# A change to a kernel

A Trainium2 kernel in Tile. Each change is traced through the code before it is run; then its result is given, and at the end why.

## The inputs

From the reference program:

~~~python
kernel_name = 'mk_conv_seq_d4_conv_nchw384_7ef116'
~~~

The reference program's inputs, by name, type and shape:

~~~text
x: float32 [8, 384, 32, 32]
L0_conv_norm_w: float32 [384]
L0_conv_in_proj_w: float32 [768, 384]
L0_conv_conv1d_w: float32 [384, 4]
L0_conv_conv1d_b: float32 [384]
L0_conv_x_proj_w: float32 [56, 384]
L0_conv_dt_proj_w: float32 [384, 24]
L0_conv_dt_proj_b: float32 [384]
L0_conv_A_log: float32 [384, 16]
L0_conv_D_param: float32 [384]
L0_conv_out_proj_w: float32 [384, 384]
L0_conv_scale_mod: float32 [1]
L0_conv_dw_w: float32 [384, 3, 3]
L0_conv_dw_b: float32 [384]
L0_conv_res_scale: float32 [1]
L1_conv_bn1_w: float32 [384]
L1_conv_bn1_b: float32 [384]
L1_conv_bn1_m: float32 [384]
L1_conv_bn1_v: float32 [384]
L1_conv_cw1: float32 [384, 384]
L1_conv_cb1: float32 [384]
L1_conv_dw: float32 [384, 1, 3, 3]
L1_conv_db: float32 [384]
L1_conv_bn2_w: float32 [384]
L1_conv_bn2_b: float32 [384]
L1_conv_bn2_m: float32 [384]
L1_conv_bn2_v: float32 [384]
L1_conv_cw2: float32 [384, 384]
L1_conv_cb2: float32 [384]
L1_conv_qkv_w: float32 [1152, 384]
L1_conv_proj_w: float32 [384, 384]
L1_conv_proj_b: float32 [384]
L1_conv_ln_w: float32 [384]
L1_conv_ln_b: float32 [384]
L1_conv_mlp_w1: float32 [384, 1536]
L1_conv_mlp_b1: float32 [1536]
L1_conv_mlp_w2: float32 [1536, 384]
L1_conv_mlp_b2: float32 [384]
L2_conv_w_lk: float32 [384, 1, 13, 13]
L2_conv_w_b0: float32 [384, 1, 5, 5]
L2_conv_w_b1: float32 [384, 1, 7, 7]
L2_conv_w_b2: float32 [384, 1, 7, 7]
L2_conv_w_b3: float32 [384, 1, 3, 3]
L2_conv_w_b4: float32 [384, 1, 3, 3]
L2_conv_w_b5: float32 [384, 1, 3, 3]
L2_conv_bn_gamma: float32 [7, 384]
L2_conv_bn_beta: float32 [7, 384]
L2_conv_bn_mean: float32 [7, 384]
L2_conv_bn_var: float32 [7, 384]
L3_conv_pw_w: float32 [384, 384]
L3_conv_pw_g: float32 [384]
L3_conv_pw_b: float32 [384]
L3_conv_pw_m: float32 [384]
L3_conv_pw_v: float32 [384]
L3_conv_dwk_w: float32 [384, 1, 13, 13]
L3_conv_dwk_g: float32 [384]
L3_conv_dwk_b: float32 [384]
L3_conv_dwk_m: float32 [384]
L3_conv_dwk_v: float32 [384]
L3_conv_dw1_w: float32 [384]
L3_conv_dw1_g: float32 [384]
L3_conv_dw1_b: float32 [384]
L3_conv_dw1_m: float32 [384]
L3_conv_dw1_v: float32 [384]
~~~

## The kernel

This version passes the check below. Parts that the changes do not touch are left out, as marked.

~~~python
from contextlib import ExitStack
import concourse.bass as bass
import concourse.tile as tile
from concourse import mybir
from concourse._compat import with_exitstack
from concourse.masks import make_identity
FP = mybir.dt.float32
AF = mybir.ActivationFunctionType
ALU = mybir.AluOpType
PSUM = bass.MemoryType.PSUM
DRAM = bass.MemoryType.DRAM
P = 128
C = 384
NC = C // P
H = 32
W = 32
L = H * W
HALF = 512
NST = 16
DTR = 24
PR = 96
NPR = C // PR
FF = 4 * C
NF = FF // P
KS = 13
KP = KS + 1
TG = 2 * H - 1
EPS5 = 1e-5
EPS6 = 1e-6
NG = C // 32
NR = NST // 4
SEG = HALF + 1
IMG = (H + 2) * (W + 2)
N_A6, N_T2, N_S2, N_W, N_IM = 7, 11, 3, 4, 6
TP = H * (KP // 2)
PADW = KS - 1
HIMG = H // 2 * (W + 2)
UL = L + 6
_BN = ["bn1", "bn2", "pw", "dwk", "dw1"] + [f"l2_{j}" for j in range(7)]
NBN = len(_BN)
_COLS = (
# ... lines 42 to 46 left out
COL = {name: i for i, name in enumerate(_COLS)}
_L2K = [(13, 1), (5, 1), (7, 1), (7, 2), (3, 3), (3, 4), (3, 5)]
def _span(s, n):
    return max(0, -s), min(n, n - s)
# ... lines 51 to 80 left out
):
    nc = tc.nc
    B = x.shape[0]
    BW = B * W
    const = ctx.enter_context(tc.tile_pool(name="const", bufs=1))
    dram = ctx.enter_context(tc.tile_pool(name="dram", bufs=1, space=DRAM))
    xv = x.rearrange("b (c p) h w -> b p c (h w)", p=P)
    RL = PADW + B * (W + PADW)
    x2_d = dram.tile([C, H, RL], FP, tag="x2_d", name="x2_d")
    y2_d = dram.tile([C, H, B, W], FP, tag="y2_d", name="y2_d")
    xp_d = dram.tile([C, H, RL], FP, tag="xp_d", name="xp_d")
    g2_d = dram.tile([C, 2, TG, KP // 2], FP, tag="g2_d", name="g2_d")
    g3_d = dram.tile([C, 2, TG, KP // 2], FP, tag="g3_d", name="g3_d")
    tp2_d = dram.tile([C // 2, P, TP], FP, tag="tp2_d", name="tp2_d")
    tp3_d = dram.tile([C // 2, P, TP], FP, tag="tp3_d", name="tp3_d")
    bias_d = dram.tile([C], FP, tag="bias_d", name="bias_d")
    biasq_d = dram.tile([4, C // 4], FP, tag="biasq_d", name="biasq_d")
    ident = const.tile([P, P], FP, tag="ident", name="ident")
    make_identity(nc, ident)
    mean_w = const.tile([P, P], FP, tag="mean_w", name="mean_w")
    nc.vector.memset(mean_w, 1.0 / C)
    eps5 = const.tile([P, 1], FP, tag="eps5", name="eps5")
    nc.vector.memset(eps5, EPS5)
    eps6 = const.tile([P, 1], FP, tag="eps6", name="eps6")
    nc.vector.memset(eps6, EPS6)
    half = const.tile([P, 1], FP, tag="half", name="half")
    nc.vector.memset(half, 0.5)
    minus1 = const.tile([P, 1], FP, tag="minus1", name="minus1")
    nc.vector.memset(minus1, -1.0)
    one = const.tile([P, 1], FP, tag="one", name="one")
    nc.vector.memset(one, 1.0)
    pk = const.tile([P, NC, len(_COLS)], FP, tag="pk", name="pk")
    nc.sync.dma_start(pk, pack.rearrange("(c p) v -> p c v", p=P))
    def vec(name, c):
        return pk[:, c, COL[name] : COL[name] + 1]
    bn_s = const.tile([P, NC, NBN], FP, tag="bn_s", name="bn_s")
    bn_t = const.tile([P, NC, NBN], FP, tag="bn_t", name="bn_t")
# ... lines 118 to 122 left out
    def bns(name, c):
        i = _BN.index(name)
        return bn_s[:, c, i : i + 1]
    def bnt(name, c):
        i = _BN.index(name)
        return bn_t[:, c, i : i + 1]
    rs = const.tile([P, 1], FP, tag="rs", name="rs")
    nc.sync.dma_start(rs, res_scale.partition_broadcast(P))
    rsm = const.tile([P, 1], FP, tag="rsm", name="rsm")
    nc.sync.dma_start(rsm, scale_mod.partition_broadcast(P))
    nc.vector.tensor_mul(rsm, rsm, rs)
    bias2 = const.tile([P, NC, 1], FP, tag="bias2", name="bias2")
    def kernels(small, large):
        off = H - 1 - KS // 2
        def merge(g, src, k, d, scale, first):
            lo = KS // 2 - d * (k // 2)
            step = 2 if d % 2 else 1
# ... lines 140 to 151 left out
        def column(t, n, name):
            return t[:, :n].rearrange("p (q i t) -> p q i t", q=2, i=TG)
        bias3 = const.tile([P, NC, 1], FP, tag="bias3", name="bias3")
        dlt = const.tile([P, NC, 1], FP, tag="dlt", name="dlt")
# ... lines 156 to 192 left out
        NP = 24
        for g_d, t_d in ((g2_d, tp2_d), (g3_d, tp3_d)):
            for at in range(0, C // 2, NP):
                for q in range(2):
                    for e in range(2):
# ... lines 198 to 201 left out
                        )
                        lo = 2 * H * q + H * e
                        nc.gpsimd.dma_start(t_d[at : at + NP, lo : lo + H, :], win)
                    yield 2
    _layers01(tc, nc, B, xv, x2_d, dram, ident, mean_w, eps5, eps6, one, half, minus1, vec, bns, bnt,
              rs, rsm, inproj_t, xproj_t, dtproj_t, outproj_t, taps1, taps3, taps3b, sel, alog,
              cw1_t, cw2_t, qkv_t, proj_t, w1, w2, headmask, mask8, mask8_t, kernels)
    NQ = C // 4
    GB = 4
    XL = RL - PADW // 2 - 6
    with tc.tile_pool(name="cw", bufs=1) as cwp, tc.tile_pool(name="cx", bufs=2) as cxp, tc.tile_pool(
        name="cps", bufs=6, space=PSUM
    ) as cps:
        toep = []
        for i in range(3):
            t = cwp.tile([P, GB, 2, H, KP // 2], FP, tag=f"toep{i}", name=f"toep{i}")
            nc.gpsimd.memset(t, 0.0)
            toep.append(t)
        xos = []
        for i in range(3):
            t = cwp.tile([P, NC, 2, RL], FP, tag=f"xo{i}", name=f"xo{i}")
            nc.gpsimd.memset(t, 0.0)
            xos.append(t)
        pwt = cwp.tile([P, NC, C], FP, tag="pwt", name="pwt")
        nc.scalar.dma_start(pwt, pw_t.rearrange("(k p) o -> p k o", p=P))
        gbias = cwp.tile([P, NQ], FP, tag="gbias", name="gbias")
        for q in range(4):
            nc.scalar.dma_start(gbias[q * H : (q + 1) * H, :], biasq_d[q, :].partition_broadcast(H))
        pbias = cwp.tile([P, NC, 1], FP, tag="pbias", name="pbias")
        for m in range(NC):
            ps = cps.tile([P, HALF], FP, tag="cv", name=f"pb_{m}")
            for k in range(NC):
                nc.tensor.matmul(
                    ps[:, 0:1], pwt[:, k, m * P : (m + 1) * P], bias2[:, k, :],
                    start=(k == 0), stop=(k == NC - 1),
# ... lines 237 to 239 left out
            )
            nc.vector.tensor_add(pbias[:, m, :], pbias[:, m, :], bias2[:, m, :])
        def conv(t_d, src_d, tag, put):
            xt = tp = None
            for g in range(NQ):
                if g % GB == 0:
                    xt = cxp.tile([P, 2 * GB, XL], FP, tag="xt", name=f"xt_{tag}_{g}")
                    for q in range(2):
                        src = bass.AP(
                            src_d.tensor, src_d[4 * g, 0, PADW - KS // 2 + q].offset,
                            [[RL, 2 * H], [2 * H * RL, 2 * GB], [1, XL]],
                        )
                        nc.gpsimd.dma_start(xt[2 * H * q : 2 * H * (q + 1)], src)
                ps = cps.tile([P, HALF], FP, tag="cv", name=f"cv_{tag}_{g}")
                if g % (GB // 2) == 0:
                    tp = toep[g // (GB // 2) % len(toep)]
                    for q in range(2):
                        for e in range(2):
                            lo = 2 * H * q + H * e
                            (nc.scalar if e else nc.sync).dma_start(
                                tp[lo : lo + H, :, e].rearrange("p g j t -> p g (j t)"),
                                t_d[2 * g : 2 * g + GB, lo : lo + H, :].rearrange("g p n -> p g n"),
                            )
                for t in range(KP // 2):
                    for e in range(2):
                        row = xt[:, 2 * (g % GB) + e, 2 * t : 2 * t + B * (W + PADW) - PADW]
                        rhs = bass.AP(
                            row.tensor, row.offset, [row.ap[0], [W + PADW, B], [1, W]]
                        )
                        nc.tensor.matmul(
                            ps[2 * H * e : 2 * H * (e + 1), 0:BW], tp[:, 2 * (g % (GB // 2)) + e, :, :, t].rearrange("p c j -> p (c j)"), rhs,
                            start=(t == 0), stop=(t == KP // 2 - 1), skip_group_check=True,
                        )
                put(g, ps[:, 0:BW])
        y2v = y2_d.rearrange("(g q) h b w -> g (q h) (b w)", q=4)
        hold = {}
        def put2(g, ps):
            if g % GB == 0:
                hold["t"] = cxp.tile([P, GB, BW], FP, tag="yt", name=f"yt_{g}")
            if g % 2:
                nc.scalar.copy(hold["t"][:, g % GB, :], ps)
            else:
                nc.vector.tensor_copy(hold["t"][:, g % GB, :], ps)
            if g % GB == GB - 1:
                nc.gpsimd.dma_start(y2v[g - GB + 1 : g + 1].rearrange("g p n -> p g n"), hold["t"])
# ... lines 285 to 287 left out
        NB = 2 * BW
        for t in range(H // 2):
            yt = cxp.tile([P, NC, NB], FP, tag="yp", name=f"yp_{t}", bufs=3)
            nc.sync.dma_start(yt, yf[:, :, t * NB : (t + 1) * NB])
            xo = xos[t % 3]
            for m in range(NC):
                ps = cps.tile([P, HALF], FP, tag="cv", name=f"pw_{t}_{m}")
                for k in range(NC):
                    nc.tensor.matmul(
                        ps[:, 0:NB], pwt[:, k, m * P : (m + 1) * P], yt[:, k, :],
                        start=(k == 0), stop=(k == NC - 1),
                    )
                tm = cxp.tile([P, NB], FP, tag="tm", name=f"tm_{t}_{m}", bufs=3)
                nc.scalar.activation(
                    tm, ps[:, 0:NB], AF.Identity, bias=pbias[:, m, :], scale=bns("pw", m)
                )
                for r in range(2):
                    mid = xo[:, m, r, PADW:RL].rearrange("p (b w) -> p b w", w=W + PADW)[:, :, 0:W]
                    nc.vector.tensor_add(
                        mid, tm[:, r * BW : (r + 1) * BW].rearrange("p (b w) -> p b w", w=W),
                        yt[:, m, r * BW : (r + 1) * BW].rearrange("p (b w) -> p b w", w=W),
                    )
            nc.gpsimd.dma_start(xf[:, :, 2 * t : 2 * t + 2, :], xo)
        ov = out.rearrange("b c h w -> (c h) b w")
        def put3(g, ps):
            ot = cxp.tile([P, BW], FP, tag="ot", name=f"ot_{g}", bufs=3)
            nc.scalar.activation(ot, ps, AF.Gelu, bias=gbias[:, g : g + 1])
            nc.gpsimd.dma_start(
                ov[g * P : (g + 1) * P], ot.rearrange("p (b w) -> p b w", w=W)
            )
        conv(tp3_d, xp_d, "b", put3)
def _layers01(tc, nc, B, xv, x2_d, dram, ident, mean_w, eps5, eps6, one, half, minus1, vec, bns, bnt,
              rs, rsm, inproj_t, xproj_t, dtproj_t, outproj_t, taps1, taps3, taps3b, sel, alog,
              cw1_t, cw2_t, qkv_t, proj_t, w1, w2, headmask, mask8, mask8_t, kernels):
    with ExitStack() as ctx:
        wp = ctx.enter_context(tc.tile_pool(name="w0", bufs=1))
        sp = ctx.enter_context(tc.tile_pool(name="s0", bufs=2))
        accp = ctx.enter_context(tc.tile_pool(name="acc0", bufs=2, space=PSUM))
        psp = ctx.enter_context(tc.tile_pool(name="ps0", bufs=3, space=PSUM))
        def scratch(shape, name):
            return dram.tile(shape, FP, tag=name, name=name)
        x1_d = scratch([B, C, L], "x1_d")
        bc_d = scratch([B, 2, 2 * NST, L], "bc_d")
# ... lines 331 to 342 left out
        chunks = lambda t: t.rearrange("b (c p) l -> b p c l", p=P)
        x1v, zv, udv, yfv = chunks(x1_d), chunks(z_d), chunks(ud_d), chunks(yf_d)
        dlv = dl_d.rearrange("b d (c p) l -> b d p c l", p=P)
        vv = v_d.rearrange("b d (c p) l -> b d p c l", p=P)
        x2v = x2_d.rearrange("(c p) h r -> c p h r", p=P)
        def const(ap, shape, tag):
            t = wp.tile(shape, FP, tag=tag, name=tag)
            nc.scalar.dma_start(t, ap)
            return t
        wx = const(xproj_t.rearrange("(k p) e -> p k e", p=P), [P, NC, DTR + 2 * NST], "wx")
        wdt = const(dtproj_t, [DTR, C], "wdt")
        t1 = const(taps1, [P, 2 * NG, 32], "t1")
        selt = const(sel, [P, 32], "selt")
        neg_a = const(alog, [P, NG, NR], "neg_a")
        nc.scalar.activation(neg_a, neg_a, AF.Exp)
        nc.vector.tensor_scalar_mul(neg_a, neg_a, -1.0)
        mask = const(headmask, [PR, PR], "mask")
        m8 = const(mask8.rearrange("(k p) e -> p k e", p=P), [P, NC, 32], "m8")
        m8t = const(mask8_t, [32, C], "m8t")
        dgd = wp.tile([P, NC, P], FP, tag="dgd", name="dgd")
        for c in range(NC):
            nc.gpsimd.tensor_scalar_mul(dgd[:, c, :], ident, vec("D", c))
        zero = wp.tile([P, C + NC + 1], FP, tag="zero", name="zero")
        nc.gpsimd.memset(zero, 0.0)
        for i in range(2):
            for t, n in ((xn_d, IMG), (u_d, UL), (h_d, IMG)):
                pads = t[i].rearrange("(c p) i -> p c i", p=P)
                for c in range(NC):
                    for a in range(0, n, C):
                        e = min(n, a + C)
                        nc.gpsimd.dma_start(pads[:, c, a:e], zero[:, 0 : e - a])
        das = []
        for i in range(2):
            t = wp.tile([P, 4 * SEG + 1], FP, tag=f"da{i}", name=f"da{i}")
            nc.gpsimd.memset(t, 0.0)
            das.append(t)
        carry = wp.tile([P, NC * NR, 4], FP, tag="carry", name="carry")
        ones = wp.tile([P, 1], FP, tag="ones", name="ones")
        nc.vector.memset(ones, 1.0)
        def psum(name):
            return psp.tile([P, HALF], FP, tag="mm", name=name)
        def long_psum(name):
            return psp.tile([P, HALF], FP, tag="mo", name=name)
        def t2(name):
            return sp.tile([P, HALF], FP, tag="t2", name=name, bufs=N_T2)
        def s2(name):
            return sp.tile([P, HALF], FP, tag="s2", name=name, bufs=N_S2)
        def a6(name):
            return sp.tile([P, NC, HALF], FP, tag="a6", name=name, bufs=N_A6)
        def wtile(ap, name):
            t = sp.tile([P, NC, C], FP, tag="w", name=name, bufs=N_W)
            nc.gpsimd.dma_start(t, ap.rearrange("(k p) o -> p k o", p=P))
            return t
        def tapw(ap, name):
            t = sp.tile([P, NG * 3, 32], FP, tag="w", name=name, bufs=N_W)
            nc.gpsimd.dma_start(t[:96], ap)
            return t
        late = []
        def defer(n, fn):
            e = [n, fn]
            late.append(e)
            return e
        def force(e):
            if e in late:
                late.remove(e)
                e[1]()
        def tick(everything=False):
            for e in list(late):
                e[0] -= 1
                if e[0] < 0 or everything:
                    late.remove(e)
                    e[1]()
        def dense(ps, w, m, rhs):
            for k in range(NC):
                nc.tensor.matmul(
                    ps, w[:, k, m * P : (m + 1) * P], rhs[k] if isinstance(rhs, list) else rhs[:, k, :],
                    start=(k == 0), stop=(k == NC - 1),
                )
        def col32(ps, lhs, rhs, taps):
            for i in range(taps):
                for j in range(4):
                    nc.tensor.matmul(
                        ps[32 * j : 32 * j + 32, :], lhs(j, i), rhs(j, i),
                        start=(i == 0), stop=(i == taps - 1), skip_group_check=True,
                    )
        def rows(t):
            return t.rearrange("p (h w) -> p h w", w=W)
        def image6(name):
            t = sp.tile([P, NC, HIMG], FP, tag="a6", name=name, bufs=N_A6)
            v = t.rearrange("p c (h w) -> p c h w", w=W + 2)
            for e in (0, W + 1):
                nc.gpsimd.memset(v[:, :, :, e : e + 1], 0.0)
            return t, [v[:, c, :, 1 : W + 1] for c in range(NC)]
        def put_image(t_d, slot, h, t):
            v = t_d[slot].rearrange("(c p) i -> p c i", p=P)
            nc.gpsimd.dma_start(v[:, :, (W + 2) + HIMG * h : (W + 2) + HIMG * (h + 1)], t)
        def conv3(t_d, slot, h, c, taps, name):
            ims = []
            for j in range(4):
                im = sp.tile([P, 18 * (W + 2)], FP, tag="im", name=f"{name}_i{j}", bufs=N_IM)
# ... lines 443 to 445 left out
                )
                nc.gpsimd.dma_start(im[:96, 0 : 18 * (W + 2) - 2], src)
                ims.append(im.rearrange("p (h w) -> p h w", w=W + 2))
            ps = psum(name)
            col32(
                ps, lambda j, i: taps[:96, (4 * c + j) * 3 + i, :],
                lambda j, i: ims[j][:96, i : i + 16, 0:W], 3,
            )
            return ps
        def rsqrt(dst, ps, eps):
            nc.scalar.activation(dst, ps, AF.Ln, bias=eps)
            nc.scalar.activation(dst, dst, AF.Exp, scale=-0.5)
        def front(b):
            xn = []
            for h in range(2):
                cols = bass.ts(h, HALF)
                xh = a6(f"xi_{b}_{h}")
                nc.gpsimd.dma_start(xh, xv[b][:, :, cols])
                stat = psum(f"ms_{b}_{h}")
                for c in range(NC):
                    sq = t2(f"sq_{b}_{c}_{h}")
                    nc.scalar.activation(sq, xh[:, c, :], AF.Square)
                    nc.tensor.matmul(stat, mean_w, sq, start=(c == 0), stop=(c == NC - 1))
                rstd = t2(f"rstd_{b}_{h}")
                rsqrt(rstd, stat, eps6)
                t, mid = image6(f"xn_{b}_{h}")
                for c in range(NC):
                    nc.vector.scalar_tensor_tensor(
                        mid[c], rows(xh[:, c, :]), vec("norm_w", c), rows(rstd), ALU.mult, ALU.mult
                    )
                put_image(xn_d, b % 2, h, t)
                xn.append(mid)
                yield 3
            uo = u_d[b % 2].rearrange("(c p) i -> p c i", p=P)
            for e in range(2):
# ... lines 481 to 501 left out
                    def local(h=h, c=c, lc=lc, xr=xr):
                        nc.vector.tensor_mul(rows(lc), rows(lc), xn[h][c])
                        nc.vector.scalar_tensor_tensor(xr, lc, rs, xr, ALU.mult, ALU.add)
                        nc.gpsimd.dma_start(x1v[b][:, c, bass.ts(h, HALF)], xr)
                    defer(1, local)
                    yield 3
            for h in range(2):
                cols = bass.ts(h, HALF)
                ucs = [a6(f"uc_{b}_{h}_{d}") for d in range(2)]
                for c in range(NC):
                    uts = []
                    for j in range(4):
                        ut = sp.tile([P, 18 * (W + 2)], FP, tag="im", name=f"ut_{b}_{h}_{c}_{j}", bufs=N_IM)
# ... lines 515 to 518 left out
                        nc.gpsimd.dma_start(ut[:, 0 : HALF + 3], src)
                        uts.append(ut)
                    for d in range(2):
                        ps = psum(f"c1_{b}_{h}_{c}_{d}")
                        col32(
                            ps, lambda j, i: t1[:, d * NG + 4 * c + j, :],
                            lambda j, i: uts[j][:, 3 * d : 3 * d + HALF], 1,
                        )
                        nc.scalar.activation(ucs[d][:, c, :], ps, AF.Silu, bias=vec("conv1d_b", c))
                    yield 2
                xds = []
                for d in range(2):
                    xd = t2(f"xd_{b}_{h}_{d}")
                    ps = psum(f"xd_{b}_{h}_{d}")
                    for k in range(NC):
                        nc.tensor.matmul(
                            ps[: DTR + 2 * NST, :], wx[:, k, :], ucs[d][:, k, :],
                            start=(k == 0), stop=(k == NC - 1),
                        )
                    nc.scalar.copy(xd[: DTR + 2 * NST, :], ps[: DTR + 2 * NST, :])
                    nc.gpsimd.dma_start(bc_d[b, d][:, cols], xd[DTR : DTR + 2 * NST, :])
                    xds.append(xd)
                    yield 3
                for d in range(2):
                    dls, ts = [], []
                    for c in range(NC):
                        ps = psum(f"dt_{b}_{h}_{d}_{c}")
                        nc.tensor.matmul(
                            ps, wdt[:, c * P : (c + 1) * P], xds[d][:DTR, :], start=True, stop=True
                        )
                        t, dl = t2(f"sp_{b}_{h}_{d}_{c}"), t2(f"dl_{b}_{h}_{d}_{c}")
                        nc.scalar.activation(t, ps, AF.Abs, bias=vec("dt_b", c))
                        nc.scalar.activation(dl, ps, AF.Relu, bias=vec("dt_b", c))
                        ts.append(t)
                        dls.append(dl)
                    for t in ts:
                        nc.scalar.activation(t, t, AF.Exp, scale=-1.0)
                    for t in ts:
                        nc.scalar.activation(t, t, AF.Ln, bias=one)
                    def deltas(h=h, d=d, dls=dls, ts=ts, ucs=ucs):
                        for c in range(NC):
                            dl, t = dls[c], ts[c]
                            nc.vector.tensor_add(dl, dl, t)
                            nc.vector.tensor_mul(t, dl, ucs[d][:, c, :])
                            nc.gpsimd.dma_start(dlv[b, d][:, c, bass.ts(h, HALF)], dl)
                            nc.gpsimd.dma_start(vv[b, d][:, c, bass.ts(h, HALF)], t)
                        if d == 1:
                            for c in range(NC):
                                nc.vector.tensor_add(ucs[0][:, c, :], ucs[0][:, c, :], ucs[1][:, c, :])
                            nc.gpsimd.dma_start(udv[b][:, :, bass.ts(h, HALF)], ucs[0])
                    defer(1, deltas)
                    yield 6
        def scan(b):
            pend = None
            units = [
                (d, h, c, r)
                for d in range(2) for h in ((0, 1) if d == 0 else (1, 0))
                for c in range(NC) for r in range(NR)
            ]
            bct = dlt = vt = acc = g = None
            def product(un):
                d, h, c, r, du, acc, cct, g = un
# ... lines 581 to 608 left out
            for i, (d, h, c, r) in enumerate(units):
                cols = bass.ts(h, HALF)
                second = i % (2 * NC * NR) >= NC * NR
                if c == 0 and r == 0:
                    bct = []
                    for e in range(NR):
                        t = sp.tile([P, 2, HALF], FP, tag="bct", name=f"bct_{b}_{d}_{h}_{e}", bufs=4)
# ... lines 616 to 624 left out
                if r == 0:
                    dlt = sp.tile([P, 4, HALF], FP, tag="rep", name=f"dlt_{b}_{d}_{h}_{c}", bufs=3)
                    vt = sp.tile([P, 4, HALF], FP, tag="rep", name=f"vr_{b}_{d}_{h}_{c}", bufs=3)
# ... lines 628 to 634 left out
                    acc = accp.tile([P, HALF], FP, tag="acc", name=f"acc_{b}_{d}_{h}_{c}")
# ... lines 636 to 647 left out
                du = sp.tile([P, 4 * SEG + 1], FP, tag="du", name=f"du_{b}_{i}", bufs=4)
# ... lines 649 to 675 left out
        v2 = wp.tile([P, NC, 1], FP, tag="v2", name="v2")
        bias1 = wp.tile([P, NC, 1], FP, tag="bias1", name="bias1")
        biasc = wp.tile([P, NC, 1], FP, tag="biasc", name="biasc")
        biasf = wp.tile([P, NF, 1], FP, tag="biasf", name="biasf")
        def fold():
            RL = x2_d.shape[2]
# ... lines 682 to 714 left out
        def prepare():
            large = lambda name: sp.tile([P, NC * C], FP, tag="w", name=name, bufs=N_W)
            yield from kernels(t2, large)
        def phi(dst, ps, name):
            t = t2(f"phi_{name}")[:, : ps.shape[1]]
            nc.scalar.activation(t, ps, AF.Square, bias=minus1)
            nc.scalar.activation(dst, t, AF.Exp, scale=-0.5, bias=half)
        def layer1(b):
# ... lines 723 to 746 left out
            for h in range(2):
                for m in range(NC):
                    ps = psum(f"c2_{b}_{m}_{h}")
                    dense(ps, w, m, dws[h])
                    t = t2(f"c2_{b}_{m}_{h}")
                    nc.scalar.activation(t, ps, AF.Identity, bias=biasc[:, m, :])
                    def residual(o=xx[h][:, m, :], t=t):
                        nc.vector.tensor_add(o, o, t)
                    res[h].append(defer(1, residual))
                    yield 3
            wk = wtile(qkv_t[:, C : 2 * C], f"wk_{b}")
            wv = wtile(qkv_t[:, 2 * C : 3 * C], f"wv_{b}")
            kvs = long_psum(f"kvs_{b}")
            nc.tensor.matmul(kvs[:, 0 : C + NC], zero[:, 0:P], zero[:, 0 : C + NC], start=True, stop=False, skip_group_check=True)
            for t in range(L // P):
                h, q = divmod(t, HALF // P)
                for e in res[h]:
                    force(e)
                pix = xx[h][:, :, q * P : (q + 1) * P]
                kp, vt = t2(f"kp_{b}_{t}"), t2(f"vt_{b}_{t}")
                for w, dst in ((wk, kp), (wv, vt)):
                    ps = psum(f"kv_{b}_{t}_{dst.name}")
                    for k in range(NC):
                        nc.tensor.matmul(
                            ps[:, :C], pix[:, k, :], w[:, k, :], start=(k == 0), stop=(k == NC - 1)
                        )
                    if w is wk:
                        phi(kp[:, :C], ps[:, :C], f"k_{b}_{t}")
                    else:
                        nc.scalar.copy(vt[:, :C], ps[:, :C])
                last = t == L // P - 1
                for a in range(NPR):
                    s = slice(a * PR, (a + 1) * PR)
                    nc.tensor.matmul(
                        kvs[:PR, s], vt[:, s], kp[:, s], start=False, stop=last, skip_group_check=True
                    )
                for c in range(NC):
                    nc.tensor.matmul(
                        kvs[:, C + c : C + c + 1], kp[:, c * P : (c + 1) * P], ones,
                        start=False, stop=last, skip_group_check=True,
                    )
                yield 6
            kv = t2(f"kv_{b}")
            nc.vector.tensor_mul(
                kv[:PR, :C].rearrange("p (a e) -> p a e", e=PR),
                kvs[:PR, :C].rearrange("p (a e) -> p a e", e=PR),
                mask.rearrange("p (o e) -> p o e", o=1).to_broadcast([PR, NPR, PR]),
            )
            ks = t2(f"ks_{b}")
            ksv = ks[:, 0 : NC * 32].rearrange("p (c e) -> p c e", e=32)
            nc.vector.tensor_mul(
                ksv, m8, kvs[:, C : C + NC].rearrange("p (c o) -> p c o", o=1).to_broadcast([P, NC, 32])
            )
            pj = a6(f"pj_{b}")
            pjv = pj.rearrange("p c n -> p (c n)")[:PR, 0 : NPR * C].rearrange("p (a o) -> p a o", o=C)
            nc.gpsimd.dma_start(pjv, proj_t.rearrange("(a p) o -> p a o", p=PR))
            for a in range(NPR):
                ps = psum(f"kvp_{b}_{a}")
                nc.tensor.matmul(
                    ps[:PR, :C], kv[:PR, a * PR : (a + 1) * PR], pjv[:, a, :], start=True, stop=True
                )
                t = t2(f"kvp_{b}_{a}")
# ... lines 809 to 814 left out
            for h in range(2):
                qp = a6(f"qp_{b}_{h}")
                qps.append(qp)
                for m in range(NC):
                    ps = psum(f"q_{b}_{h}_{m}")
                    dense(ps, wq, m, xx[h])
                    phi(qp[:, m, :], ps, f"q_{b}_{h}_{m}")
                    yield 3
            for h in range(2):
                den = psum(f"den_{b}_{h}")
                for k in range(NC):
                    nc.tensor.matmul(
                        den[:32, :], ksv[:, k, :], qps[h][:, k, :], start=(k == 0), stop=(k == NC - 1)
                    )
                rz = t2(f"rz_{b}_{h}")
                nc.scalar.activation(rz[:32, :], den[:32, :], AF.Ln, bias=eps6[:32])
                nc.scalar.activation(rz[:32, :], rz[:32, :], AF.Exp, scale=-1.0)
                rzs.append(rz)
                yield 3
            for h in range(2):
                for k in range(NC):
                    ps = psum(f"rzb_{b}_{h}_{k}")
                    nc.tensor.matmul(
                        ps, m8t[:, k * P : (k + 1) * P], rzs[h][:32, :], start=True, stop=True
                    )
                    nc.vector.tensor_mul(qps[h][:, k, :], qps[h][:, k, :], ps)
                yield 3
            for h in range(2):
                for m in range(NC):
                    ps = psum(f"pj_{b}_{h}_{m}")
                    dense(ps, kvp, m, qps[h])
                    o = xx[h][:, m, :]
                    nc.vector.scalar_tensor_tensor(o, ps, vec("proj_b", m), o, ALU.add, ALU.add)
                    yield 3
            for h in range(2):
                mu = psum(f"mu_{b}_{h}")
                for k in range(NC):
                    nc.tensor.matmul(mu, mean_w, xx[h][:, k, :], start=(k == 0), stop=(k == NC - 1))
                xn = a6(f"ln_{b}_{h}")
                xns.append(xn)
                for k in range(NC):
                    nc.vector.tensor_sub(xn[:, k, :], xx[h][:, k, :], mu)
                yield 3
            for h in range(2):
                xn = xns[h]
                var = psum(f"var_{b}_{h}")
                for k in range(NC):
                    sq = t2(f"vs_{b}_{h}_{k}")
                    nc.scalar.activation(sq, xn[:, k, :], AF.Square)
                    nc.tensor.matmul(var, mean_w, sq, start=(k == 0), stop=(k == NC - 1))
                rstd = t2(f"rst1_{b}_{h}")
                rsqrt(rstd, var, eps5)
                for k in range(NC):
                    nc.vector.tensor_mul(xn[:, k, :], xn[:, k, :], rstd)
                yield 3
            for h in range(2):
                acc = [long_psum(f"mo_{b}_{h}_{m}") for m in range(NC)]
                for i in range(FF // C):
                    wa = wtile(w1_d[:, i * C : (i + 1) * C], f"w1_{b}_{h}_{i}")
                    wb = wtile(w2[i * C : (i + 1) * C, :], f"w2_{b}_{h}_{i}")
                    for f in range(NC):
# ... lines 876 to 884 left out
                        yield 6
                def last(h=h, acc=acc):
                    for m in range(NC):
                        o = xx[h][:, m, :]
# ... lines 889 to 898 left out
                defer(0, last)
                yield 0
        for _ in front(0):
            tick()
        tick(everything=True)
        rounds = 4 * NC * NR
        for b in range(B):
            work = []
            if b + 1 < B:
                work.append([front(b + 1), 108, 0])
            if b > 0:
                work.append([layer1(b - 1), 310, 0])
            if b == 0:
                work.append([fold(), 30, 0])
            if b == 1:
                work.append([prepare(), 64, 0])
            need = sum(n for _, n, _ in work)
            done = 0
            for i, _ in enumerate(scan(b)):
# ... lines 918 to 930 left out
        for _ in layer1(B - 1):
            tick()
        tick(everything=True)
def kernel(**inputs):
# ... lines 935 to 937 left out
    def a(name):
        return np.asarray(inputs[name])
    x = a("x")
    B = x.shape[0]
    l0 = lambda n: a("L0_conv_" + n)
# ... lines 943 to 945 left out
    cols = {}
# ... lines 947 to 955 left out
    cols.update(norm_w=l0("norm_w"), conv1d_b=l0("conv1d_b"), dt_b=l0("dt_proj_b"), D=l0("D_param"), dw_b0=l0("dw_b"))
# ... lines 957 to 960 left out
    def taps(w, order):
        n = len(order[0])
        m = np.zeros((32, n, C // 32, w.shape[1], 32), np.float32)
        for c in range(32):
            m[c, :, :, :, c] = w.reshape(C // 32, 32, -1, w.shape[2])[:, c][:, :, order[0]].transpose(2, 0, 1)
        return m.reshape(32 * n, -1, 32)
    cw = l0("conv1d_w").reshape(C, 1, 4)
    taps1 = np.concatenate([taps(cw, [[0, 1, 2, 3]]), taps(cw, [[3, 2, 1, 0]])], axis=1)
    alog = l0("A_log").reshape(C // 32, 32, NST // 4, 4).transpose(1, 3, 0, 2).reshape(P, C // 32, NST // 4)
    def kern(w, flip=False):
        w = w[:, 0].transpose(0, 2, 1)
        return (w[:, :, ::-1] if flip else w).reshape(C, -1)
    arrays = {
        "x": x,
        "pack": np.stack([cols[n] for n in _COLS], axis=1),
        "inproj_t": l0("in_proj_w").T,
        "xproj_t": l0("x_proj_w").T,
        "dtproj_t": l0("dt_proj_w").T,
        "outproj_t": l0("out_proj_w").T,
        "scale_mod": l0("scale_mod"),
        "res_scale": l0("res_scale"),
        "cw1_t": l1("cw1").T,
        "cw2_t": l1("cw2").T,
# ... lines 984 to 1001 left out
    for name, v in arrays.items():
        v = np.ascontiguousarray(v)
        feed[f"in_{name}"] = v
        args.append(nc.dram_tensor(f"in_{name}", v.shape, mybir.dt.from_np(v.dtype), kind="ExternalInput").ap())
    args.append(nc.dram_tensor("out_0", (B, C, H, W), FP, kind="ExternalOutput").ap())
# ... lines 1007 to 1011 left out
~~~

## The check

Each version is built for the chip and then run in the instruction-level simulator with its race detector on. The run must end, and the outputs must be finite and agree with the reference within bounds. A version can fail by a data race, a semaphore race, a deadlock, NaN or inf, wrong values, a read of memory that it has not written, or a refusal by the build. The simulator fills memory that was never written with NaN and refuses most reads of bytes that still belong to an earlier tile. Tile gives a tile its slot at its first write; tiles of one tag take their slots in the order in which the code first writes them, while other ready work may be reordered; a deadlock over slots is found when the kernel is built. The race detector takes semaphore waits and drains, with what follows from them, as order. Queue order serves between TensorE's matmuls and transposes, except in the row-tile case below; on another engine it does not order a compute instruction's write after an earlier compute instruction's read, whatever the distance. It also counts as data races, when nothing orders them, two engines on one PSUM bank and 32-partition quadrant, reads included; two matmuls from different row tiles of one tiling mode into one bank and quadrant; and two Pool instructions in which different Q7 cores both read or both write the same 16 partitions, the cores being counted from each operand's start partition. A wait on an engine's compute instruction covers its earlier compute instructions. Most reads of SBUF or PSUM bytes last written under another tensor's name are refused, padding included.

## Change 1, to the kernel above

~~~diff
--- before.py
+++ after.py
@@ -33,7 +33,7 @@
 IMG = (H + 2) * (W + 2)
 N_A6, N_T2, N_S2, N_W, N_IM = 7, 11, 3, 4, 6
 TP = H * (KP // 2)
-PADW = KS - 1
+PADW = KS // 2
 HIMG = H // 2 * (W + 2)
 UL = L + 6
 _BN = ["bn1", "bn2", "pw", "dwk", "dw1"] + [f"l2_{j}" for j in range(7)]
@@ -85,7 +85,7 @@
     const = ctx.enter_context(tc.tile_pool(name="const", bufs=1))
     dram = ctx.enter_context(tc.tile_pool(name="dram", bufs=1, space=DRAM))
     xv = x.rearrange("b (c p) h w -> b p c (h w)", p=P)
-    RL = PADW + B * (W + PADW)
+    RL = PADW + B * (W + PADW) + 2
     x2_d = dram.tile([C, H, RL], FP, tag="x2_d", name="x2_d")
     y2_d = dram.tile([C, H, B, W], FP, tag="y2_d", name="y2_d")
     xp_d = dram.tile([C, H, RL], FP, tag="xp_d", name="xp_d")
@@ -208,7 +208,7 @@
               cw1_t, cw2_t, qkv_t, proj_t, w1, w2, headmask, mask8, mask8_t, kernels)
     NQ = C // 4
     GB = 4
-    XL = RL - PADW // 2 - 6
+    XL = RL - 1
     with tc.tile_pool(name="cw", bufs=1) as cwp, tc.tile_pool(name="cx", bufs=2) as cxp, tc.tile_pool(
         name="cps", bufs=6, space=PSUM
     ) as cps:
@@ -240,24 +240,27 @@
             )
             nc.vector.tensor_add(pbias[:, m, :], pbias[:, m, :], bias2[:, m, :])
         def conv(t_d, src_d, tag, put):
-            xt = tp = None
+            xt = tp = flip = None
             for g in range(NQ):
                 if g % GB == 0:
                     xt = cxp.tile([P, 2 * GB, XL], FP, tag="xt", name=f"xt_{tag}_{g}")
-                    for q in range(2):
-                        src = bass.AP(
-                            src_d.tensor, src_d[4 * g, 0, PADW - KS // 2 + q].offset,
-                            [[RL, 2 * H], [2 * H * RL, 2 * GB], [1, XL]],
-                        )
-                        nc.gpsimd.dma_start(xt[2 * H * q : 2 * H * (q + 1)], src)
+                    flip = g // GB % 2
+                    src = bass.AP(
+                        src_d.tensor, src_d[4 * g, 0, 0].offset,
+                        [[RL, 2 * H], [2 * H * RL, 2 * GB], [1, XL]],
+                    )
+                    half0, half1 = (xt[2 * H * e : 2 * H * (e + 1)] for e in (flip, 1 - flip))
+                    nc.gpsimd.dma_start(half0, src)
+                    nc.vector.tensor_copy(half1[:, :, 0 : XL - 1], half0[:, :, 1:XL])
                 ps = cps.tile([P, HALF], FP, tag="cv", name=f"cv_{tag}_{g}")
                 if g % (GB // 2) == 0:
                     tp = toep[g // (GB // 2) % len(toep)]
                     for q in range(2):
                         for e in range(2):
                             lo = 2 * H * q + H * e
+                            to = 2 * H * (q ^ flip) + H * e
                             (nc.scalar if e else nc.sync).dma_start(
-                                tp[lo : lo + H, :, e].rearrange("p g j t -> p g (j t)"),
+                                tp[to : to + H, :, e].rearrange("p g j t -> p g (j t)"),
                                 t_d[2 * g : 2 * g + GB, lo : lo + H, :].rearrange("g p n -> p g n"),
                             )
                 for t in range(KP // 2):
@@ -302,7 +305,7 @@
                     tm, ps[:, 0:NB], AF.Identity, bias=pbias[:, m, :], scale=bns("pw", m)
                 )
                 for r in range(2):
-                    mid = xo[:, m, r, PADW:RL].rearrange("p (b w) -> p b w", w=W + PADW)[:, :, 0:W]
+                    mid = xo[:, m, r, PADW : PADW + B * (W + PADW)].rearrange("p (b w) -> p b w", w=W + PADW)[:, :, 0:W]
                     nc.vector.tensor_add(
                         mid, tm[:, r * BW : (r + 1) * BW].rearrange("p (b w) -> p b w", w=W),
                         yt[:, m, r * BW : (r + 1) * BW].rearrange("p (b w) -> p b w", w=W),
@@ -349,8 +352,12 @@
             t = wp.tile(shape, FP, tag=tag, name=tag)
             nc.scalar.dma_start(t, ap)
             return t
-        wx = const(xproj_t.rearrange("(k p) e -> p k e", p=P), [P, NC, DTR + 2 * NST], "wx")
-        wdt = const(dtproj_t, [DTR, C], "wdt")
+        wx = const(xproj_t.rearrange("(k p) e -> p k e", p=P), [P, NC, 64], "wx")
+        wdt = wp.tile([P, C], FP, tag="wdt", name="wdt")
+        for d in range(2):
+            nc.scalar.dma_start(wdt[64 * d : 64 * d + DTR, :], dtproj_t)
+        ones = wp.tile([P, P], FP, tag="ones", name="ones")
+        nc.gpsimd.memset(ones, 1.0)
         t1 = const(taps1, [P, 2 * NG, 32], "t1")
         selt = const(sel, [P, 32], "selt")
         neg_a = const(alog, [P, NG, NR], "neg_a")
@@ -377,8 +384,6 @@
             nc.gpsimd.memset(t, 0.0)
             das.append(t)
         carry = wp.tile([P, NC * NR, 4], FP, tag="carry", name="carry")
-        ones = wp.tile([P, 1], FP, tag="ones", name="ones")
-        nc.vector.memset(ones, 1.0)
         def psum(name):
             return psp.tile([P, HALF], FP, tag="mm", name=name)
         def long_psum(name):
@@ -452,22 +457,35 @@
                 lambda j, i: ims[j][:96, i : i + 16, 0:W], 3,
             )
             return ps
-        def rsqrt(dst, ps, eps):
-            nc.scalar.activation(dst, ps, AF.Ln, bias=eps)
-            nc.scalar.activation(dst, dst, AF.Exp, scale=-0.5)
+        def rsqrt_mean(srcs, eps, name):
+            stat = psum(f"{name}_s")
+            for k, src in enumerate(srcs):
+                for j in range(4):
+                    nc.tensor.matmul(
+                        stat[32 * j : 32 * j + 32, 0:P], mean_w[:, 0:32], src[:, j * P : (j + 1) * P],
+                        start=(k == 0), stop=(k == NC - 1), skip_group_check=True,
+                    )
+            r = t2(f"{name}_r")[:, 0:P]
+            nc.scalar.activation(r, stat[:, 0:P], AF.Ln, bias=eps)
+            nc.scalar.activation(r, r, AF.Exp, scale=-0.5)
+            ps = psum(f"{name}_b")
+            for j in range(4):
+                nc.tensor.matmul(
+                    ps[:, j * P : (j + 1) * P], ones[32 * j : 32 * j + 1, :], r[32 * j : 32 * j + 1, :],
+                    start=True, stop=True,
+                    skip_group_check=True,
+                )
+            return ps
         def front(b):
             xn = []
             for h in range(2):
                 cols = bass.ts(h, HALF)
                 xh = a6(f"xi_{b}_{h}")
                 nc.gpsimd.dma_start(xh, xv[b][:, :, cols])
-                stat = psum(f"ms_{b}_{h}")
+                sqs = [t2(f"sq_{b}_{c}_{h}") for c in range(NC)]
                 for c in range(NC):
-                    sq = t2(f"sq_{b}_{c}_{h}")
-                    nc.scalar.activation(sq, xh[:, c, :], AF.Square)
-                    nc.tensor.matmul(stat, mean_w, sq, start=(c == 0), stop=(c == NC - 1))
-                rstd = t2(f"rstd_{b}_{h}")
-                rsqrt(rstd, stat, eps6)
+                    nc.scalar.activation(sqs[c], xh[:, c, :], AF.Square)
+                rstd = rsqrt_mean(sqs, eps6, f"ms_{b}_{h}")
                 t, mid = image6(f"xn_{b}_{h}")
                 for c in range(NC):
                     nc.vector.scalar_tensor_tensor(
@@ -526,25 +544,26 @@
                         )
                         nc.scalar.activation(ucs[d][:, c, :], ps, AF.Silu, bias=vec("conv1d_b", c))
                     yield 2
-                xds = []
+                xd = t2(f"xd_{b}_{h}")
+                ps = psum(f"xd_{b}_{h}")
+                for k in range(NC):
+                    for d in range(2):
+                        nc.tensor.matmul(
+                            ps[64 * d : 64 * d + 64, :], wx[:, k, :], ucs[d][:, k, :],
+                            start=(k == 0), stop=(k == NC - 1), skip_group_check=True,
+                        )
+                nc.scalar.copy(xd, ps)
                 for d in range(2):
-                    xd = t2(f"xd_{b}_{h}_{d}")
-                    ps = psum(f"xd_{b}_{h}_{d}")
-                    for k in range(NC):
+                    lo = 64 * d + DTR
+                    nc.gpsimd.dma_start(bc_d[b, d][:, cols], xd[lo : lo + 2 * NST, :])
+                yield 3
+                for c in range(NC):
+                    dls, ts = [], []
+                    for d in range(2):
+                        ps = psum(f"dt_{b}_{h}_{d}_{c}")
+                        at = slice(64 * d, 64 * d + DTR)
                         nc.tensor.matmul(
-                            ps[: DTR + 2 * NST, :], wx[:, k, :], ucs[d][:, k, :],
-                            start=(k == 0), stop=(k == NC - 1),
-                        )
-                    nc.scalar.copy(xd[: DTR + 2 * NST, :], ps[: DTR + 2 * NST, :])
-                    nc.gpsimd.dma_start(bc_d[b, d][:, cols], xd[DTR : DTR + 2 * NST, :])
-                    xds.append(xd)
-                    yield 3
-                for d in range(2):
-                    dls, ts = [], []
-                    for c in range(NC):
-                        ps = psum(f"dt_{b}_{h}_{d}_{c}")
-                        nc.tensor.matmul(
-                            ps, wdt[:, c * P : (c + 1) * P], xds[d][:DTR, :], start=True, stop=True
+                            ps, wdt[at, c * P : (c + 1) * P], xd[at, :], start=True, stop=True
                         )
                         t, dl = t2(f"sp_{b}_{h}_{d}_{c}"), t2(f"dl_{b}_{h}_{d}_{c}")
                         nc.scalar.activation(t, ps, AF.Abs, bias=vec("dt_b", c))
@@ -555,19 +574,17 @@
                         nc.scalar.activation(t, t, AF.Exp, scale=-1.0)
                     for t in ts:
                         nc.scalar.activation(t, t, AF.Ln, bias=one)
-                    def deltas(h=h, d=d, dls=dls, ts=ts, ucs=ucs):
-                        for c in range(NC):
-                            dl, t = dls[c], ts[c]
+                    def deltas(h=h, c=c, dls=dls, ts=ts, ucs=ucs):
+                        for d in range(2):
+                            dl, t = dls[d], ts[d]
                             nc.vector.tensor_add(dl, dl, t)
                             nc.vector.tensor_mul(t, dl, ucs[d][:, c, :])
                             nc.gpsimd.dma_start(dlv[b, d][:, c, bass.ts(h, HALF)], dl)
                             nc.gpsimd.dma_start(vv[b, d][:, c, bass.ts(h, HALF)], t)
-                        if d == 1:
-                            for c in range(NC):
-                                nc.vector.tensor_add(ucs[0][:, c, :], ucs[0][:, c, :], ucs[1][:, c, :])
-                            nc.gpsimd.dma_start(udv[b][:, :, bass.ts(h, HALF)], ucs[0])
+                        nc.vector.tensor_add(ucs[0][:, c, :], ucs[0][:, c, :], ucs[1][:, c, :])
+                        nc.gpsimd.dma_start(udv[b][:, c, bass.ts(h, HALF)], ucs[0][:, c, :])
                     defer(1, deltas)
-                    yield 6
+                    yield 3
         def scan(b):
             pend = None
             units = [
@@ -757,7 +774,10 @@
             wk = wtile(qkv_t[:, C : 2 * C], f"wk_{b}")
             wv = wtile(qkv_t[:, 2 * C : 3 * C], f"wv_{b}")
             kvs = long_psum(f"kvs_{b}")
-            nc.tensor.matmul(kvs[:, 0 : C + NC], zero[:, 0:P], zero[:, 0 : C + NC], start=True, stop=False, skip_group_check=True)
+            nc.tensor.matmul(
+                kvs[: PR + 1, 0:C], zero[:, 0 : PR + 1], zero[:, 0:C], start=True, stop=False,
+                skip_group_check=True,
+            )
             for t in range(L // P):
                 h, q = divmod(t, HALF // P)
                 for e in res[h]:
@@ -773,17 +793,17 @@
                     if w is wk:
                         phi(kp[:, :C], ps[:, :C], f"k_{b}_{t}")
                     else:
-                        nc.scalar.copy(vt[:, :C], ps[:, :C])
+                        vv1 = vt[:, : C + NPR].rearrange("p (a e) -> p a e", e=PR + 1)
+                        nc.gpsimd.memset(vv1[:, :, PR : PR + 1], 1.0)
+                        nc.scalar.copy(
+                            vv1[:, :, 0:PR], ps[:, :C].rearrange("p (a e) -> p a e", e=PR)
+                        )
                 last = t == L // P - 1
                 for a in range(NPR):
                     s = slice(a * PR, (a + 1) * PR)
                     nc.tensor.matmul(
-                        kvs[:PR, s], vt[:, s], kp[:, s], start=False, stop=last, skip_group_check=True
-                    )
-                for c in range(NC):
-                    nc.tensor.matmul(
-                        kvs[:, C + c : C + c + 1], kp[:, c * P : (c + 1) * P], ones,
-                        start=False, stop=last, skip_group_check=True,
+                        kvs[: PR + 1, s], vv1[:, a, :], kp[:, s], start=False, stop=last,
+                        skip_group_check=True,
                     )
                 yield 6
             kv = t2(f"kv_{b}")
@@ -792,10 +812,17 @@
                 kvs[:PR, :C].rearrange("p (a e) -> p a e", e=PR),
                 mask.rearrange("p (o e) -> p o e", o=1).to_broadcast([PR, NPR, PR]),
             )
+            nc.scalar.copy(kv[PR : PR + 1, :C], kvs[PR : PR + 1, :C])
+            kss = psum(f"kss_{b}")
+            for c in range(NC):
+                nc.tensor.matmul(
+                    kss[:, c : c + 1], kv[PR : PR + 1, c * P : (c + 1) * P], ones[PR : PR + 1, 0:1],
+                    start=True, stop=True, skip_group_check=True,
+                )
             ks = t2(f"ks_{b}")
             ksv = ks[:, 0 : NC * 32].rearrange("p (c e) -> p c e", e=32)
             nc.vector.tensor_mul(
-                ksv, m8, kvs[:, C : C + NC].rearrange("p (c o) -> p c o", o=1).to_broadcast([P, NC, 32])
+                ksv, m8, kss[:, 0:NC].rearrange("p (c o) -> p c o", o=1).to_broadcast([P, NC, 32])
             )
             pj = a6(f"pj_{b}")
             pjv = pj.rearrange("p c n -> p (c n)")[:PR, 0 : NPR * C].rearrange("p (a o) -> p a o", o=C)
@@ -857,13 +884,10 @@
                 yield 3
             for h in range(2):
                 xn = xns[h]
-                var = psum(f"var_{b}_{h}")
+                sqs = [t2(f"vs_{b}_{h}_{k}") for k in range(NC)]
                 for k in range(NC):
-                    sq = t2(f"vs_{b}_{h}_{k}")
-                    nc.scalar.activation(sq, xn[:, k, :], AF.Square)
-                    nc.tensor.matmul(var, mean_w, sq, start=(k == 0), stop=(k == NC - 1))
-                rstd = t2(f"rst1_{b}_{h}")
-                rsqrt(rstd, var, eps5)
+                    nc.scalar.activation(sqs[k], xn[:, k, :], AF.Square)
+                rstd = rsqrt_mean(sqs, eps5, f"var_{b}_{h}")
                 for k in range(NC):
                     nc.vector.tensor_mul(xn[:, k, :], xn[:, k, :], rstd)
                 yield 3
@@ -905,7 +929,7 @@
         for b in range(B):
             work = []
             if b + 1 < B:
-                work.append([front(b + 1), 108, 0])
+                work.append([front(b + 1), 90, 0])
             if b > 0:
                 work.append([layer1(b - 1), 310, 0])
             if b == 0:
@@ -974,7 +998,7 @@
         "x": x,
         "pack": np.stack([cols[n] for n in _COLS], axis=1),
         "inproj_t": l0("in_proj_w").T,
-        "xproj_t": l0("x_proj_w").T,
+        "xproj_t": np.pad(l0("x_proj_w").T, ((0, 0), (0, 64 - DTR - 2 * NST))),
         "dtproj_t": l0("dt_proj_w").T,
         "outproj_t": l0("out_proj_w").T,
         "scale_mod": l0("scale_mod"),
~~~

### Trace

1. Hunks in diff order.
- `PADW` goes from 12 to 6; `RL` gains 2; `XL = RL - 1`. Touches `x2_d`, `xp_d`, `xos`, `xt`.
- `conv`: one DMA fills `half0`, a VectorE copy fills `half1` shifted by one; `flip` swaps halves of `xt` and `tp`.
- `mid` slice of `xo` ends at `PADW + B * (W + PADW)`.
- `wx` is 64 wide, `wdt` is `[P, C]` with copies at partitions 0 and 64, `ones` becomes `[P, P]`, set on GpSimd.
- `rsqrt_mean` replaces `rsqrt`: two "mm" tiles, one `t2` tile, 12 + 4 matmuls.
- `front`: three `sqs` tiles, `rstd` in PSUM; `xd` merged for both `d`; `c` and `d` loops swapped; `deltas` per `c`.
- `layer1`: `kvs` seed narrowed, `vv1` with a ones column, new `kss`, `rsqrt_mean` for the variance.
- Work count 108 to 90; host pads `xproj_t` to 64 columns.

2. Padding. `KS // 2` = 6, so the old start `PADW - KS // 2 + q` becomes `q`; the new source offset 0 matches q = 0. Is a gap of 6 enough? Output column w of image b reads row columns 38b + w + tap, tap 0..12. For w = 31, tap 12: 38b + 43. Image b holds 38b + 6 .. 38b + 37, the gap is 38b + 38 .. 38b + 43, so real taps stay inside the gap. Tap 13 (`KP` = 14) reaches 38b + 44, the next image's first column; its weight is set in lines that are left out. The writers of `x2_d` in `fold` and `last` are left out as well.

3. `xt` extents. `XL` = 38B + 7. `row` runs from 2t to 2t + 38B − 6; at t = 6 the last column read is 38B + 5. `half1[:, :, 0 : XL - 1]` covers columns 0..38B + 5, exactly enough; column 38B + 6 of `half1` is unwritten and unread. `half0` is read up to `XL - 1`, all written by the DMA, whose source stays below `RL` = 38B + 8. The two extra columns of `xp_d` come from `xos`, memset whole. Closed for the printed side.

4. `flip`. g = 0: flip 0, `half0` = partitions 0..63 (q = 0), `half1` = 64..127 (q = 1), `to` = `lo`. g = 4: flip 1, `half0` = 64..127, `half1` = 0..63; `to = 2 * H * (q ^ flip) + H * e` sends q = 0 weights to 64 and 96, q = 1 to 0 and 32. `tp` loads at g = 4 and 6 both see flip 1. Within each half the block e·H is written at index e, as before, so the zero blocks from the `toep` memset keep their places. Weights and data agree. The copy has one input, starting at 0 or 64, and disjoint partitions from its output.

5. First half of `rsqrt_mean`. For each k, j: `stat[32 * j : 32 * j + 32, 0:P]` from `mean_w[:, 0:32]` and `src[:, j * P : (j + 1) * P]`. K = 128, the row position is 0 for all; these are four column tiles in four quadrants of one bank. The Trainium skill, PSUM — Partial Sum Buffer, states that `first_mm` clears bits only in the quadrants written, so the `start` of j = 1 leaves the group of j = 0 intact. All 128 partitions of `stat[:, 0:P]` are written before `Ln` reads them. Quadrant j holds the mean for pixels 128j..128j + 127. Sound.

6. Second half: `ps[:, j * P : (j + 1) * P], ones[32 * j : 32 * j + 1, :], r[32 * j : 32 * j + 1, :]`.
- j = 0: operands start at partition 0, K = 1, M = 128, output partitions 0..127, columns 0..127.
- j = 1: operands start at partition 32, output partitions 0..127, columns 128..255.
- j = 2: start 64, columns 256..383. j = 3: start 96, columns 384..511.
The Trainium skill, TensorE: Matmul & The Clock Gate, says the row position of the tile comes from the start partition of the operands. These are four row tiles, at rows 0, 32, 64, 96, all of one shape. `ps` is one `[P, HALF]` fp32 tile, 2048 bytes per partition, one bank; each matmul writes all four quadrants of it. Is anything ordering j = 0 before j = 1? All four wait on the same producers, the `Exp` into `r` and the `ones` memset, and on the slot of `ps`; no instruction of another engine touches `ps` between them, and Tile gives two TensorE instructions queue order only. The check does not accept queue order across row tiles and counts such a pair in one bank and quadrant as a race. Disjoint columns do not help, since the PSUM rules go by bank and quadrant. The values would be right, each matmul being `start=True, stop=True` on its own columns, but the pair j = 0, j = 1 conflicts on every schedule, at `ms_0_0_b` in `front(0)`, h = 0.

7. `rstd` in PSUM. `scalar_tensor_tensor(mid[c], rows(xh[:, c, :]), vec("norm_w", c), rows(rstd), ...)` has one PSUM tensor input, which VectorE allows; `tensor_mul(xn, xn, rstd)` likewise. Slots: `stat` and `ps` take two of three "mm" slots; `stat` is released after `Ln`, `ps` after VectorE reads issued before the `yield`. `sqs` and `r` take four of eleven `t2` slots. No cycle in these lines.

8. Merged `xd`. Groups d = 0 and d = 1 write partitions 0..63 and 64..127 with K = 128, separate quadrants, so all of `ps` is written before `nc.scalar.copy(xd, ps)`. `wx` shape matches the host pad, 56 + 8 = 64. `bc_d` reads partitions 24..55 and 88..119. The `dt` matmuls use row positions 0 and 64, but each takes its own `psum(...)` tile, hence its own bank; `wdt[at]` covers exactly the partitions 0..23 and 64..87 the DMAs wrote. `deltas` uses `ucs[0][:, c, :]` for d = 0 before the add overwrites it, an order Tile tracks on the tile.

9. `layer1`. The seed writes `kvs[:97, 0:C]`, all four quadrants; the accumulating matmuls write `kvs[:97, s]` with `vv1[:, a, :]` of 97 columns, 388 ≤ 512. Row 96 gathers the column sums of `kp`. Memset and copy write disjoint columns of `vt`. The `kss` matmuls all sit at row position 96, one row tile, each a closed group; `kss[:, 0:NC]` is fully written. The ScalarE read `kvs[96:97]` lies in quadrant 3, the VectorE read `kvs[:96]` in quadrants 0..2. The variance call repeats the conflict of step 6, later in time.

10. Weighing. The build could still object to the partition-shifted copy or to slot order under the new pacing, whose loop is left out; the printed lines give no ground for it. A NaN from the two new columns of `x2_d` depends on unseen writers and would come only after `_layers01`. The row-tile conflict of step 6 is certain and is met in the first section of `front(0)`. The forecast is a data race on the PSUM bank of `ms_0_0_b`.

Verdict before the run: it fails with a data race (chance of passing: 5 in 100).

### Result

The version failed with a data race.

~~~text
PsumBankConflict: PSUM bank conflict (core 0): PE WRITE(ms_0_0_b_253) and the earlier PE WRITE(ms_0_0_b_253) both use PSUM bank 4, partitions 0-31, and nothing orders them: the earlier instruction is PE instruction #14 and engine PE is only synchronized with PE instructions through #13. PSUM collision: two Tensor Engine matmuls from different row tiles (stationary operands at SBUF partitions 0 and 32, tiling mode 32x128) write the same PSUM bank quadrant (partitions 0-127 and 0-127) without ordering. The PE array runs different row tiles of one tiling mode concurrently; on trn2 this is NRT error 1004 (PSUM_COLLISION) at 4 or more fp32 columns per matmul and silently wrong sums at 1-2 columns.
Prior Instruction I-254 :  PE Matmult wait:S[Activation_49]>=8 out=[dt.float32@ms_0_0_b_253_set:[[512, 128], [1, 128]]] in=[dt.float32@ms_0_0_r_250_set:[[512, 1], [1, 128]], dt.float32@ones_132_set:[[128, 1], [1, 128]]] start_tensor_calc=True stop_tensor_calc=True tile_size=(32, 128) tile_position=(0, 0) 
Current Instruction I-255 :  PE Matmult out=[dt.float32@ms_0_0_b_253_set+128:[[512, 128], [1, 128]]] in=[dt.float32@ms_0_0_r_250_set+16384:[[512, 1], [1, 128]], dt.float32@ones_132_set+4096:[[128, 1], [1, 128]]] start_tensor_calc=True stop_tensor_calc=True tile_size=(32, 128) tile_position=(32, 0) 
~~~

## Trying a fix

Step 6 of the trace already found this fault: I-254 and I-255 are j = 0 and j = 1 of the broadcast loop, tile positions (0, 0) and (32, 0), both writing bank 4 of ms_0_0_b. The variance call shares the helper. A repair needs one row tile for the whole bank.

~~~diff
--- before.py
+++ after.py
@@ -466,14 +466,14 @@
                         start=(k == 0), stop=(k == NC - 1), skip_group_check=True,
                     )
-            r = t2(f"{name}_r")[:, 0:P]
-            nc.scalar.activation(r, stat[:, 0:P], AF.Ln, bias=eps)
-            nc.scalar.activation(r, r, AF.Exp, scale=-0.5)
+            r = t2(f"{name}_r")
+            nc.gpsimd.memset(r, 0.0)
+            nc.scalar.activation(stat[:, 0:P], stat[:, 0:P], AF.Ln, bias=eps)
+            for j in range(4):
+                nc.scalar.activation(
+                    r[32 * j : 32 * j + 1, j * P : (j + 1) * P], stat[32 * j : 32 * j + 1, 0:P],
+                    AF.Exp, scale=-0.5,
+                )
             ps = psum(f"{name}_b")
-            for j in range(4):
-                nc.tensor.matmul(
-                    ps[:, j * P : (j + 1) * P], ones[32 * j : 32 * j + 1, :], r[32 * j : 32 * j + 1, :],
-                    start=True, stop=True,
-                    skip_group_check=True,
-                )
+            nc.tensor.matmul(ps, ones, r, start=True, stop=True)
             return ps
         def front(b):
~~~

Each 128-column block of r holds one nonzero row, 32j, so a single K = 128 matmul with ones broadcasts it and leaves no pair of row tiles in the bank. The logarithm stays in the fp32 stat tile, so the t2 and mm tile counts do not grow, and no SBUF is added. The remaining risks are faults the early stop hid, such as in the left-out writers of the x2_d padding. They weigh moderately. Chance of passing: 77 in 100.

The patched version passed the check.

The run confirms that one K = 128 matmul per broadcast ends the reported race, and that the build and the simulator accept the `Ln` written in place into `stat`; the patched version was not run on a chip. The patch cures the fault without extra order between matmuls. One row tile for the whole bank was one repair, not a need: a PSUM tile for each row tile, or a wait between the matmuls, would also meet the rule. It gives up the four K = 1 matmuls, and `r` now needs a GpSimd memset and four one-partition `Exp` instructions. The variance call takes the same helper; the printed code shows no further place to mend.

## Why change 1 failed

The message states the deciding rule, and the Trainium skill, PSUM — Partial Sum Buffer, agrees: different row tiles of one tiling mode may not write one bank and quadrant together, and software must separate them. Before the change, each statistic came from K = 128 matmuls with `mean_w` that wrote all 512 columns, so a single row tile served the bank and queue order was enough.

A run on the chip would be harmed too: at 128 fp32 columns per matmul, above the threshold of 4, message and skill page both give error 1004.

The trace in hindsight. Steps 5 and 6 decided it: the first loop of the helper keeps one row position, and the second does not. The doubts of step 10 are settled as far as the check goes: the build accepted the partition-shifted copy and the new pacing, and the patched version, which leaves the padding and `conv` alone, shows no NaN from `x2_d`. The repeat at the variance call, named in step 9, is gone as well, since both calls share the repaired helper. Step 2 (tap 13, writers of `x2_d`) was left open because of left-out lines, and the slot remark of step 7 covered only the printed ones.

To carry over. When a change slices matmul operands at different start partitions (0, 32, 64, 96), check whether the outputs share a PSUM bank and quadrant. Disjoint columns and queue order do not separate row tiles of one tiling mode; separate PSUM tiles, a wait between the matmuls or a single row position avoid the collision.
